# A change to a kernel

A Trainium2 kernel in raw Bass. Each change is traced through the code before it is run; then its result is given, and at the end why.

## The inputs

From the reference program:

~~~python
kernel_name = 'mk_metaformer_d1_conv_nchw256_0f2dba'
_drawn_inputs = setup_inputs
def setup_inputs(seed: int = 0):
    np.random.seed(seed)
    _w = jnp.asarray
    def _rec_inputs():
        import jax
        import jax.numpy as jnp
        _gk = jax.random.key(seed)
        x = -0.0009896 + 1 * jax.random.normal(jax.random.fold_in(_gk, 1), (2, 256, 56, 56), jnp.float32)
        return x
    x = _rec_inputs()
    def _L0_conv_setup():
        import jax, jax.numpy as jnp
        import numpy as np
        K = 7
        NH = 8
        def _window_start(L, k):
            i = jnp.arange(L)
            return jnp.clip(i - k // 2, 0, L - k)
        key = jax.random.key(seed)
        ks = jax.random.split(key, 5)
        B, C, H, W = (2, 256, 56, 56)
        return {'x': jax.random.normal(ks[0], (B, C, H, W), dtype=jnp.float32), 'w_qkv': jax.random.normal(ks[1], (3 * C, C), dtype=jnp.float32) * 0.02, 'b_qkv': jnp.zeros((3 * C,), dtype=jnp.float32), 'rpb': jax.random.normal(ks[2], (NH, 2 * K - 1, 2 * K - 1), dtype=jnp.float32) * 0.02, 'w_proj': jax.random.normal(ks[3], (C, C), dtype=jnp.float32) * 0.02, 'b_proj': jnp.zeros((C,), dtype=jnp.float32)}
    _L0_conv_all = _L0_conv_setup()
    _L0_conv_in = {k: v for k, v in _L0_conv_all.items() if k in ('w_qkv', 'b_qkv', 'rpb', 'w_proj', 'b_proj', )}
    del _L0_conv_all
    def _L0_ffn_setup():
        import jax, jax.numpy as jnp
        import numpy as np
        TOP_K = 2
        key = jax.random.key(seed)
        ks = jax.random.split(key, 4)
        B, L, D, H, E = (8, 4096, 256, 1024, 8)
        s = 0.02
        return {'x': jax.random.normal(ks[0], (B, L, D), jnp.float32), 'Wg': jax.random.normal(ks[1], (D, E), jnp.float32) * s, 'bg': jnp.zeros((E,), jnp.float32), 'W1': jax.random.normal(ks[2], (E, D, H), jnp.float32) * s, 'b1': jnp.zeros((E, H), jnp.float32), 'W2': jax.random.normal(ks[3], (E, H, D), jnp.float32) * s, 'b2': jnp.zeros((E, D), jnp.float32)}
    _L0_ffn_all = _L0_ffn_setup()
    _L0_ffn_in = {k: v for k, v in _L0_ffn_all.items() if k in ('Wg', 'bg', 'W1', 'b1', 'W2', 'b2', )}
    del _L0_ffn_all
    return {
        "x": x,
        "L0_conv_w_qkv": _L0_conv_in["w_qkv"],
        "L0_conv_b_qkv": _L0_conv_in["b_qkv"],
        "L0_conv_rpb": _L0_conv_in["rpb"],
        "L0_conv_w_proj": _L0_conv_in["w_proj"],
        "L0_conv_b_proj": _L0_conv_in["b_proj"],
        "L0_ffn_Wg": _L0_ffn_in["Wg"],
        "L0_ffn_bg": _L0_ffn_in["bg"],
        "L0_ffn_W1": _L0_ffn_in["W1"],
        "L0_ffn_b1": _L0_ffn_in["b1"],
        "L0_ffn_W2": _L0_ffn_in["W2"],
        "L0_ffn_b2": _L0_ffn_in["b2"],
    }
def setup_inputs(seed=0):
    import zlib
    import numpy as np
    out = dict(_drawn_inputs(seed))
    spreads = {'L0_conv_b_qkv': (0.0, 0.1),
     'L0_conv_b_proj': (0.0, 0.1),
     'L0_ffn_bg': (0.0, 0.1),
     'L0_ffn_b1': (0.0, 0.307),
     'L0_ffn_b2': (0.0, 0.1)}
    factors = {'L0_conv_w_qkv': 3.096, 'L0_conv_rpb': 28.237}
    for name, (base, spread) in spreads.items():
        noise = np.random.default_rng([zlib.crc32(name.encode()), seed]).standard_normal(out[name].shape)
        drawn = base * np.exp(spread * noise) if base else spread * noise
        out[name] = jnp.asarray(drawn.astype(out[name].dtype))
    for name, factor in factors.items():
        out[name] = (out[name] * factor).astype(out[name].dtype)
    return out
~~~

## The kernel

This version passes the check below. Parts that the changes do not touch are left out, as marked.

~~~python
import math
import concourse.bass as bass
from concourse import mybir
from contextlib import ExitStack
F32 = mybir.dt.float32
F16 = mybir.dt.float16
BF16 = mybir.dt.bfloat16
I32 = mybir.dt.int32
U32 = mybir.dt.uint32
ALU = mybir.AluOpType
ACT = mybir.ActivationFunctionType
AX = mybir.AxisListType
# ... lines 13 to 15 left out
NH, HD, WIN = 8, 32, 7
HALF = WIN // 2
QR, QC = 8, 8
TQ = QR * QC
QT = 112
HP = NH // 2
VW = 4 * HD + 2
VROW = HP * VW
KR, KCOL = QR + WIN - 1, QC + WIN - 1
KEYS = KR * KCOL
# ... lines 26 to 31 left out
KC_ROWS = KR // 2
CK = KC_ROWS * KCOL
MODC = 24
NEG = -30000.0
BIAS_R, BIAS_C = KR + HALF * 2, KCOL + HALF * 2
# ... lines 37 to 39 left out
HC = FH // 128
# ... lines 41 to 52 left out
WSCALE = 64.0
# ... lines 54 to 58 left out
def key_col(t):
    return min(max(QC * t - HALF, 0), W - KCOL)
def stage_a(nc, x, wqkv, bqk, brow, rpb, w1, ident, rpb_pad, rpb_cols, qk_hi, qk_lo, v_rows, bias, w1s):
    with ExitStack() as c:
        def sb(name, shape, dt):
            return c.enter_context(nc.sbuf_tensor(name, shape, dt))
# ... lines 65 to 68 left out
        w_hi = sb("a_w_hi", [128, KC, 3 * C], F16)
        w_lo = sb("a_w_lo", [128, KC, 3 * C], F16)
# ... lines 71 to 82 left out
        xt_hi = sb("a_xt_hi", [128, 2, KC, BAND], F16)
        xt_lo = sb("a_xt_lo", [128, 2, KC, BAND], F16)
        o_hi = sb("a_o_hi", [128, 2, 4, BAND], F16)
        o_lo = sb("a_o_lo", [128, 2, 4, BAND], F16)
        v_sb = sb("a_v", [QT, 2, TPG * HP, VW], F16)
# ... lines 88 to 103 left out
        hi_ok = sem("a_hi_ok")
# ... lines 105 to 133 left out
        with nc.Block() as block:
# ... lines 135 to 183 left out
            def _(dve):
# ... lines 185 to 199 left out
                def scale(s):
# ... lines 201 to 209 left out
                def low_half(s):
                    dve.wait_ge(hi_ok, 1)
                    dve.sem_inc(hi_ok, -1)
                    dve.tensor_tensor(xt_lo[:, s], ps_t[:, :, 0:BAND], xt_hi[:, s], ALU.subtract).then_inc(xt_ok, 1)
                def step(s, last):
# ... lines 215 to 218 left out
                    for m in range(4):
# ... lines 220 to 225 left out
                        if m == 0 and not last:
                            scale(1 - s)
# ... lines 228 to 257 left out
                scale(0)
# ... lines 259 to 273 left out
            def _(act):
# ... lines 275 to 277 left out
                def roots(s):
                    act.wait_ge(var_ok, 1)
                    act.sem_inc(var_ok, -1)
                    act.activation(sd[:, s, :], st2[:, s, :, 1], ACT.Sqrt, bias=eps[:, :]).then_inc(sd_ok, 1)
                def high_half(s):
                    act.wait_ge(t_ok, 1)
                    act.sem_inc(t_ok, -1)
                    act.copy(xt_hi[:, s], ps_t[:, :, 0:BAND]).then_inc(hi_ok, 1)
                def w1_high(s, e):
                    act.wait_ge(w1_ld[s], 16)
                    act.sem_inc(w1_ld[s], -16)
                    act.activation(w1_part(0, e, s), w1_in[:, s], ACT.Copy, scale=WSCALE)
                def w1_scaled(s):
                    act.activation(w1_in[:, s], w1_in[:, s], ACT.Copy, scale=WSCALE).then_inc(w1_hi, 1)
                def step(s, e, last):
# ... lines 293 to 296 left out
                    for m in range(4):
# ... lines 298 to 300 left out
                        else:
                            act.activation(kept(o_hi, s, m), chunk(ps_q, m), ACT.Identity,
                                           bias=b_qk[:, m:m + 1]).then_inc(qh_ok, 1)
# ... lines 304 to 322 left out
                        step(s, i + 1, False)
                step(0, E - 1, False)
                step(1, E - 1, True)
                for s in range(2):
                    act.wait_ge(stored_hi[s], 16)
                    act.wait_ge(stored_v[s], 16)
            @block.gpsimd
            def _(pool):
                def split_w1(s, e):
                    pool.wait_ge(w1_hi, 1)
                    pool.sem_inc(w1_hi, -1)
                    pool.tensor_tensor(w1_part(1, e, s), w1_in[:, s], w1_part(0, e, s), ALU.subtract).then_inc(w1_free, 1)
                pool.memset(pad[:, :, :], 0.0).then_inc(pad_step, 1)
                pool.wait_ge(pad_step, 1)
                pool.dma_start(pad[:, QR - 1:QR - 1 + RPB, QC - 1:QC - 1 + RPB], rpb).then_inc(pad_in, 16)
                pool.wait_ge(pad_in, 16)
                pool.dma_start(rpb_pad, pad[:, :, :]).then_inc(pad_in, 16)
                pool.wait_ge(pad_in, 32)
                for j in range(QC):
                    pool.dma_start(rpb_cols[j], rpb_pad[:, :, QC - 1 - j:QC - 1 - j + BIAS_C]).then_inc(pad_in, 16)
                for s in range(2):
                    split_w1(s, 0)
                pool.wait_ge(pad_in, 32 + 16 * QC)
                for i in range(QR):
                    for h in range(2):
                        pool.dma_start(bias[h * TQ + i * QC:h * TQ + (i + 1) * QC],
                                       rpb_cols[:, h * HP:(h + 1) * HP, QR - 1 - i:QR - 1 - i + BIAS_R, :]
                                       ).then_inc(pad_in, 16)
                with pool.Fori(0, GROUPS // 2) as i:
                    for s in range(2):
                        split_w1(s, i + 1)
                pool.wait_ge(pad_in, 32 + 16 * QC + 32 * QR)
            @block.tensor
            def _(pe):
                pe.wait_ge(ident_in, 16)
                parts = ((w_hi, xt_hi), (w_hi, xt_lo), (w_lo, xt_hi))
                def transposes(s):
                    pe.wait_ge(xn_ok, 1)
                    pe.sem_inc(xn_ok, -1)
                    for k in range(KC):
                        for t in range(TPG):
                            last = pe.transpose(ps_t[:, k, t * QT:(t + 1) * QT], xn[:, s, t, k * 128:(k + 1) * 128],
                                                id_a[0:QT, 0:QT])
                    last.then_inc(t_ok, 1)
                def step(s, last):
                    pe.wait_ge(xt_ok, 1)
                    pe.sem_inc(xt_ok, -1)
                    for m in range(4):
                        if m < 2:
                            pe.matmul(ps_q[:, m, 0:BAND], b_rows[:, m * 128:(m + 1) * 128], even[:, :], start=True, stop=False)
                        for n in range(3 * KC):
                            (w, xx), k = parts[n % 3], n // 3
                            mm = pe.matmul(ps_q[:, m, 0:BAND], w[:, k, m * 128:(m + 1) * 128], xx[:, s, k, :],
                                           start=n == 0 and m >= 2, stop=n == 3 * KC - 1)
                        mm.then_inc(q_ok, 1)
                    if not last:
                        transposes(1 - s)
                    pe.wait_ge(v_free, 1)
                    pe.sem_inc(v_free, -1)
                    for t in range(TPG):
                        out = ps_v[0:QT, t // 2, (t % 2) * C:(t % 2 + 1) * C]
                        pe.matmul(out, even[:, 0:QT], b_rows[:, C:2 * C], start=True, stop=False)
                        for n in range(3 * KC):
                            (w, xx), k = parts[n % 3], n // 3
                            mm = pe.matmul(out, xx[:, s, k, t * QT:(t + 1) * QT], w[:, k, 2 * C:3 * C],
                                           start=False, stop=n == 3 * KC - 1)
                        if t % 2:
                            mm.then_inc(v_ok, 1)
                transposes(0)
                pe.wait_ge(w_ok, 1)
                pe.wait_ge(even_ok, 1)
                with pe.Fori(0, GROUPS // 2 - 1):
                    for s in range(2):
                        step(s, False)
                step(0, False)
                step(1, True)
def stage_b(nc, qk_hi, qk_lo, v_rows, bias, q_mask, k_mask, ident16, attn):
    with ExitStack() as c:
        def sb(name, shape, dt):
            return c.enter_context(nc.sbuf_tensor(name, shape, dt))
# ... lines 403 to 408 stand in the diff
        q_st1 = sb("b_q1", [128, 2, HP, 2, BAND], F16)
        q_st2 = sb("b_q2", [96, 2, HP, 2, BAND], F16)
# ... lines 411 to 420 stand in the diff
        ps_p = c.enter_context(nc.psum_tensor("b_ps_p", [128, 2, 1024], F16))
        ps_o = c.enter_context(nc.psum_tensor("b_ps_o", [128, 2, 512], F32))
        ident_in = sem("b_ident_in")
        q_mask_in = sem("b_q_mask_in")
        band_in = [sem(f"b_band_in{i}") for i in range(2)]
        v_in = [sem(f"b_v_in{i}") for i in range(COLS)]
        clear = sem("b_clear")
        q_clear = sem("b_q_clear")
        s_ok = sem("b_s_ok")
        m_ok = sem("b_m_ok")
        p_ok = sem("b_p_ok")
        hi_ok = sem("b_hi_ok")
        lo_ok = sem("b_lo_ok")
        t_ok = sem("b_t_ok")
        pt_ok = sem("b_pt_ok")
        o_ok = sem("b_o_ok")
        norm = sem("b_norm")
        scaled = sem("b_scaled")
        o_free = sem("b_o_free")
        o_out = sem("b_o_out")
        v_free = sem("b_v_free")
        qk_used = sem("b_qk_used")
        stored = [sem(f"b_stored{i}") for i in range(COLS)]
        grid = attn.rearrange("(b h w) c -> b h w c", b=B, h=H)
        v_grid = v_rows.rearrange("(b h w) c -> b h w c", b=B, h=H)
        TP = 2 * COLS
# ... lines 447 to 454 stand in the diff
            return j // SPT if j is not None and j < STEPS and j % SPT == 0 else None
        with nc.Block() as block:
            @block.sync
            def _(sp):
                sp.dma_start(id_b[:, :], ident16).then_inc(ident_in, 16)
                k_rows = ((k_st1, 0, 0, qk_hi), (k_st1, 32, 0, qk_lo), (k_st1, 64, 1, qk_hi),
                          (k_st1, 96, 1, qk_lo), (k_st2, 0, 0, qk_hi), (k_st2, 32, 1, qk_hi))
                q_rows = ((q_st1, 0, 0, qk_hi), (q_st1, 32, 0, qk_hi), (q_st1, 64, 1, qk_hi),
                          (q_st1, 96, 1, qk_hi), (q_st2, 0, 0, qk_lo), (q_st2, 32, 1, qk_lo))
                def load_k(s, r0, rows):
                    for dst, row, h, src in rows:
                        sp.dma_start(dst[row:row + 32, s, :, :],
                                     src[:, 2 + h, bass.ds(s * H * W + r0 * W, KR * W)].rearrange("(h d) n -> d h n", d=HD)
                                     ).then_inc(band_in[s], 16)
                def load_q(s, r, rows):
                    for dst, row, h, src in rows:
                        sp.dma_start(dst[row:row + 32, s, :, h, :],
                                     src[:, h, bass.ds(s * H * W + r * BAND, BAND)].rearrange("(h d) n -> d h n", d=HD)
                                     ).then_inc(band_in[s], 16)
                def load_mask(s, r):
                    cls = 0 if r == 0 else (2 if r == BANDS - 1 else 1)
                    sp.dma_start(k_st2[64:96, s], k_mask[cls].rearrange("p (a n) -> p a n", a=1
                                                                       ).to_broadcast([32, HP, KR * W])
                                 ).then_inc(band_in[s], 16)
                def load_part(s, r, r0, part):
                    if part in (0, 1):
                        load_k(s, r0, k_rows[3 * part:3 * part + 3])
                    elif part in (2, 3):
                        load_q(s, r, q_rows[3 * part - 6:3 * part - 3])
                    elif isinstance(r, int):
                        load_mask(s, r)
                    else:
                        sp.sem_inc(band_in[s], 16)
                def load_v(s, t, r0):
                    for j in range(2):
                        sp.dma_start(v_st[:, t, j, :],
                                     v_grid[s, bass.ds(r0 + j * KC_ROWS, KC_ROWS), key_col(t):key_col(t) + KCOL, :]
                                     ).then_inc(v_in[t], 16)
                def pair(r, r0, r_next, r0_next):
                    for s in range(2):
                        for t in range(COLS):
                            n = s * COLS + t
                            sp.wait_ge(v_free, n + 1)
                            if s == 0:
                                load_v(1, t, r0)
                            elif r_next is not None:
                                load_v(0, t, r0_next)
                            if r_next is not None and 1 <= t <= 5:
                                if t == 1:
                                    sp.wait_ge(qk_used, s + 1)
                                load_part(s, r_next, r0_next, t - 1)
                    if r_next is not None:
                        sp.sem_inc(qk_used, -2)
                    sp.sem_inc(v_free, -TP)
                for part in (0, 1, 4):
                    load_part(0, 0, 0, part)
                sp.wait_ge(q_clear, 2)
                for part in (2, 3):
                    load_part(0, 0, 0, part)
                for s in range(2):
                    sp.dma_start(q_st2[64:96, s].rearrange("p a h n -> p (a h) n"),
                                 q_mask.rearrange("p (a n) -> p a n", a=1).to_broadcast([32, 2 * HP, BAND])
                                 ).then_inc(q_mask_in, 16)
                for t in range(COLS):
                    load_v(0, t, 0)
                for part in range(5):
                    load_part(1, 0, 0, part)
                pair(0, 0, 1, QR - HALF)
                with sp.Fori(1, BANDS - 2) as r:
                    pair(r, r * QR - HALF, r + 1, (r + 1) * QR - HALF)
                pair(BANDS - 2, (BANDS - 2) * QR - HALF, BANDS - 1, H - KR)
                pair(BANDS - 1, H - KR, None, None)
            @block.tensor
            def _(pe):
                pe.wait_ge(ident_in, 16)
                pe.wait_ge(clear, 1)
                pe.wait_ge(q_mask_in, 32)
                pe.sem_inc(o_free, 2)
                def scores(j):
                    s, t = j // SPS, j // SPT % COLS
                    if j % SPS == 0:
                        pe.wait_ge(band_in[s], 13 * 16)
                        pe.sem_inc(band_in[s], -13 * 16)
                    for u in range(2):
                        hp = 2 * (j % SPT) + u
                        for rows, q, k in ((128, q_st1, k_st1), (96, q_st2, k_st2)):
                            mm = pe.matmul(ps_s[:, j % 4, u * KEYS:(u + 1) * KEYS],
                                           q[0:rows, s, hp].rearrange("p h (q t) -> p t (h q)", t=COLS)[:, t, :],
                                           k[0:rows, s, hp, :].rearrange("p (r w) -> p r w", w=W
                                                                         )[:, :, key_col(t):key_col(t) + KCOL],
                                           start=q is q_st1, stop=q is q_st2)
                    mm.then_inc(s_ok, 1)
                    return j % SPS == SPS - 1
                def transposes(j):
                    for u in range(2):
                        for half in range(2):
# ... lines 551 to 557 stand in the diff
                    t = n % COLS
                    if j % SPT == 0:
                        pe.wait_ge(o_free, 1)
                        pe.sem_inc(o_free, -1)
                        pe.wait_ge(v_in[t], 32)
                        pe.sem_inc(v_in[t], -32)
                    for u in range(2):
                        hp = 2 * (j % SPT) + u
                        terms = [(m, half, part) for m in range(2) for half, part in ((0, 0), (0, 1), (1, 0))]
                        for i, (m, half, part) in enumerate(terms):
                            width = 2 * HD if part else PVW
                            at = hp * VW + part * PVW
                            last = pe.matmul(ps_o[:, n % 2, hp * PVW:hp * PVW + width], pt_sb[:, j % 4, 4 * u + 2 * half + m, :],
                                             v_st[:, t, m, at:at + width], start=i == 0, stop=i == len(terms) - 1)
                            if u == 0 and i == 0 and signal is not None:
                                last.then_inc(signal, 1)
                    if j % SPT == SPT - 1:
                        last.then_inc(o_ok, 1)
                def pair(first, last):
                    used = {q: 0 for q in (lo_ok, pt_ok)}
                    def take(q):
                        used[q] += 1
                        pe.wait_ge(q, used[q])
                    for k in range(STEPS + (V_LAG if last else 0)):
                        tr, va = (earlier(k, lag, first) for lag in (T_LAG, V_LAG))
                        if tr is not None and tr < STEPS:
                            take(lo_ok)
                        band_done = scores(k) if k < STEPS else False
                        if va is not None:
                            take(pt_ok)
                        if tr is not None and tr < STEPS:
                            transposes(tr)
                        if va is not None:
                            values(va, qk_used if band_done else None)
                    for q, n in used.items():
                        pe.sem_inc(q, -n)
                pair(True, False)
                with pe.Fori(1, BANDS - 1):
                    pair(False, False)
                pair(False, True)
            @block.vector
            def _(dve):
                dve.memset(q_st1[:, :, :, :, :].rearrange("p s a h n -> p (s a h n)").bitcast(F32), 0.0).then_inc(q_clear, 1)
                dve.memset(p16[:, :, :].rearrange("p a n -> p (a n)").bitcast(F32), 0.0).then_inc(clear, 1)
                def bias_and_max(j, u, off):
                    t, hp = j // SPT % COLS, 2 * (j % SPT) + u
# ... lines 604 to 613 stand in the diff
                    used = {q: 0 for q in (p_ok, o_ok, norm, scaled)}
                    def take(q):
                        used[q] += 1
                        dve.wait_ge(q, used[q])
# ... lines 618 to 624 stand in the diff
                        take(o_ok)
                        dve.reciprocal(inv[:, n % 2, :], heads(n)[:, :, 2 * HD]).then_inc(norm, 1)
                    def normalise(n):
                        dve.wait_ge(stored[n % COLS], 32)
                        dve.sem_inc(stored[n % COLS], -32)
                        take(norm)
                        for h in range(2):
                            lanes = slice(h * TQ, (h + 1) * TQ)
                            done = dve.tensor_tensor(
                                o_sb[lanes, n % COLS], heads(n)[lanes, :, h * HD:(h + 1) * HD],
                                inv[lanes, n % 2, :].rearrange("p (a b) -> p a b", b=1).to_broadcast([TQ, HP, HD]),
                                ALU.mult)
                        done.then_inc(scaled, 1)
                    def release():
                        take(scaled)
                        dve.sem_inc(o_out, 1)
                        dve.sem_inc(v_free, 1)
                        dve.sem_inc(o_free, 1)
                    for k in range(STEPS + (FREE_LAG + 1 if last else 0)):
                        if k < STEPS:
                            bias_and_max(k, 0, off)
                        if tile_of(earlier(k, FREE_LAG, first)) is not None:
                            release()
                        if k < STEPS:
                            bias_and_max(k, 1, off)
                        n, ca = tile_of(earlier(k, NORM_LAG, first)), earlier(k, CAST_LAG, first)
                        if n is not None:
                            invert(n)
                        if ca is not None and ca < STEPS:
                            cast(ca)
                        if n is not None:
                            normalise(n)
                    used[s_ok] = STEPS
                    for q, n in used.items():
                        dve.sem_inc(q, -n)
                pair(row_offset(0), True, False)
                with dve.Fori(1, BANDS - 1):
                    pair(row_offset(1), False, False)
                pair(row_offset(BANDS - 1), False, True)
                for t in range(COLS):
                    dve.wait_ge(stored[t], 32)
            @block.scalar
# ... lines 667 to 674 stand in the diff
                        act.sem_inc(o_out, -1)
                    s, t = n // COLS, n % COLS
                    act.dma_start(grid[s, bass.ds(r * QR, QR), t * QC:(t + 1) * QC, h * 128:(h + 1) * 128],
                                  o_sb[h * TQ:(h + 1) * TQ, t].rearrange("p a d -> p (a d)")
                                  ).then_inc(stored[t], 16)
                def pair(r, first, last):
                    used = 0
                    for k in range(STEPS + (STORE_LAG + 2 if last else 0)):
                        if k < STEPS:
                            for u in range(2):
                                exponential(k, u)
                        for h in range(2):
                            n = tile_of(earlier(k, STORE_LAG + h, first))
                            if n is not None:
                                store(r if k >= STORE_LAG + h else r - 1, n, h)
                        ev = earlier(k, EVAC_LAG, first)
                        if ev is not None and ev < STEPS:
                            used += 1
                            act.wait_ge(t_ok, used)
                            act.copy(pt_sb[:, ev % 4, :, :].rearrange("p m q -> p (m q)").bitcast(I32),
                                     ps_p[0:CK, ev % 2, :].bitcast(I32)).then_inc(pt_ok, 1)
                    act.sem_inc(m_ok, -2 * STEPS)
                    act.sem_inc(t_ok, -used)
                pair(0, True, False)
                with act.Fori(1, BANDS - 1) as r:
                    pair(r, False, False)
                pair(BANDS - 1, False, True)
            @block.gpsimd
            def _(pool):
                pool.memset(q_st2[:, :, :, :, :].rearrange("p s a h n -> p (s a h n)").bitcast(F32), 0.0).then_inc(q_clear, 1)
                def pair(first, last):
                    used = 0
                    for k in range(STEPS + (CAST_LAG if last else 0)):
                        j = earlier(k, CAST_LAG, first)
# ... lines 709 to 715 stand in the diff
                with pool.Fori(1, BANDS - 1):
                    pair(False, False)
                pair(False, True)
def stage_c(nc, x, attn, wproj, bproj, wg, bg, ident, w2, consts, tri, tok_no, tiles, b1, b2, ident16, x1_out, slots_dram,
            spare, carry, w2s, keep):
    with ExitStack() as c:
        def sb(name, shape, dt):
            return c.enter_context(nc.sbuf_tensor(name, shape, dt))
        def sem(name):
            return c.enter_context(nc.semaphore(name))
        id_c = sb("c_ident", [128, 128], F32)
        w_p = sb("c_w_p", [128, KC, C], F32)
        w_g = sb("c_w_g", [128, KC, E], F32)
        b_f = sb("c_b_f", [128, C], F32)
        b_part = sb("c_b_part", [128, C], BF16)
        b_rows = sb("c_b_rows", [128, C], BF16)
        even = sb("c_even", [128, 128], BF16)
        b_g = sb("c_b_g", [128, E], F32)
        eps = sb("c_eps", [128, 1], F32)
        cf = sb("c_consts", [128, C_CONSTS], F32)
        tri_sb = sb("c_tri", [128, 2, 128], BF16)
        tok_sb = sb("c_tok", [128, STEPS_C * GPS], I32)
        a_sb = sb("c_a", [128, 2, GPS, C], F32)
        x_sb = sb("c_x", [128, 2, GPS, C], F32)
        x1 = sb("c_x1", [128, 2, GPS, C], F32)
        xn = sb("c_xn", [128, 2, GPS, C], F32)
        xs = sb("c_xs", [128, XS_RING, GPS, ROW], I32)
        at = sb("c_at", [128, KC, GPS * 128], F32)
        xt = sb("c_xt", [128, KC, GPS * 128], F32)
        st6 = sb("c_st6", [128, GPS, 6], F32)
        st2 = sb("c_st2", [128, 2, GPS, 2], F32)
        sd = sb("c_sd", [128, 2, GPS], F32)
        rs = sb("c_rs", [128, 2, GPS], F32)
        shift = sb("c_shift", [128, 2, GPS], F32)
        top_i = sb("c_top_i", [128, GPS, 8], U32)
        hot = sb("c_hot", [128, 2, 2 * GPS + 1, E], BF16)
        pos = sb("c_pos", [128, 2 * GPS, E], F32)
        row_f = sb("c_row_f", [128, 2 * GPS], F32)
        slot = sb("c_slot", [128, XS_RING, 2 * GPS], I32)
        w_in = sb("c_w_in", [128, 2, WCH], F32)
        tc = sb("c_tiles", [1, T_CONSTS], F32)
        n_t = sb("c_n_t", [1, E], F32)
        cnt = sb("c_cnt", [1, E], F32)
        fill = sb("c_fill", [1, E, MAXT], F32)
        ones = sb("c_ones", [1, E], F32)
        n_end = sb("c_n_end", [1, E + 1], F32)
        first = sb("c_first", [1, E + 1], F32)
        jump = sb("c_jump", [1, E], F32)
        past = sb("c_past", [1, NT, E], F32)
        move = sb("c_move", [1, NT, E], F32)
        start = sb("c_start", [1, NT], F32)
        pad_no = sb("c_pad_no", [1, E], I32)
        expert_f = sb("c_expert_f", [1, NT], F32)
        ps_a = c.enter_context(nc.psum_tensor("c_ps_a", [128, KC, 512], F32))
        ps_p = c.enter_context(nc.psum_tensor("c_ps_p", [128, 2, 512], F32))
        ps_x = c.enter_context(nc.psum_tensor("c_ps_x", [128, KC, 512], F32))
        ps_g = c.enter_context(nc.psum_tensor("c_ps_g", [128, 512], F32))
        ps_r = c.enter_context(nc.psum_tensor("c_ps_r", [128, 512], F32))
        iota = cf[:, 0:E]
        base = cf[:, E:2 * E]
        xs16 = xs[:, :, :, :].bitcast(F16)
        xs_f = xs[:, :, :, :].bitcast(F32)
        at_expert = tc[0:1, 0:E + 1]
        tile_no = tc[0:1, E + 1:E + 1 + NT]
        full_at = tc[0:1, E + 1 + NT:E + 1 + NT + MAXT]
        w_ld = sem("c_w_ld")
        b_ld = sem("c_b_ld")
        k_in = sem("c_k_in")
        keep_in = sem("c_keep_in")
        spare_in = sem("c_spare_in")
        ready = sem("c_ready")
        a_in = [sem(f"c_a_in{i}") for i in range(2)]
        x_in = [sem(f"c_x_in{i}") for i in range(2)]
        a_tr = sem("c_a_tr")
        at_ok = sem("c_at_ok")
        p_ok = sem("c_p_ok")
        add_ok = sem("c_add_ok")
        own = sem("c_own")
        var_ok = sem("c_var_ok")
        sd_ok = sem("c_sd_ok")
# ... lines 796 to 799 left out
        hi_ok = sem("c_hi_ok")
# ... lines 801 to 824 left out
        with nc.Block() as block:
# ... lines 826 to 881 left out
            def _(pe):
# ... lines 883 to 892 left out
                def project(i):
# ... lines 894 to 901 left out
                    last.then_inc(p_ok, 1)
# ... lines 903 to 945 left out
            def _(act):
# ... lines 947 to 951 left out
                def roots(i):
                    act.wait_ge(var_ok, i + 1)
                    n = groups(i)
                    act.activation(sd[:, i % 2, 0:n], st2[:, i % 2, 0:n, 1], ACT.Sqrt, bias=eps[:, :]).then_inc(sd_ok, 1)
                def normalise(i):
# ... lines 957 to 959 left out
                    for g in range(groups(i)):
                        last = act.activation(xn[:, i % 2, g, :], x1[:, i % 2, g, :], ACT.Identity,
                                              bias=shift[:, i % 2, g:g + 1], scale=rs[:, i % 2, g:g + 1])
                    last.then_inc(xn_ok, 1)
                def high_half(i):
# ... lines 965 to 968 left out
                    act.copy(xs16[:, i % XS_RING, 0:n, 0:C], xn[:, i % 2, 0:n]).then_inc(hi_ok, 1)
# ... lines 970 to 973 left out
                def high_w2(p):
                    act.wait_ge(w2_ld[p % 2], 16 * (p // 2 + 1))
                    act.activation(w2_part(0, p), w_in[:, p % 2], ACT.Copy, scale=WSCALE).then_inc(w2_hi, 1)
# ... lines 977 to 1006 left out
            def _(dve):
# ... lines 1008 to 1025 left out
                def residual(i):
# ... lines 1027 to 1031 left out
                    dve.wait_ge(p_ok, i + 1)
# ... lines 1033 to 1080 left out
                def low_half(i):
                    r, n = i % XS_RING, groups(i)
                    dve.wait_ge(hi_ok, i + 1)
# ... lines 1084 to 1089 left out
                def tables():
# ... lines 1091 to 1100 left out
                    link(dve.scalar_tensor_tensor(first[:, :], n_end[:, :], -float(ST), at_expert, ALU.mult, ALU.add))
# ... lines 1102 to 1106 left out
                    link(dve.tensor_tensor(jump[:, :], first[:, 1:E + 1], first[:, 0:E], ALU.subtract))
# ... lines 1108 to 1142 left out
def stage_e(nc, slots_dram, out, w1s, w2s, keep):
    with ExitStack() as c:
        def sb(name, shape, dt):
            return c.enter_context(nc.sbuf_tensor(name, shape, dt))
# ... lines 1147 to 1152 left out
        xt = sb("e_xt", [128, 2, 2, 4, 128], F16)
        gf = sb("e_gf", [128, 4, ST], F32)
        g_hi = sb("e_g_hi", [128, 2, HC, ST], F16)
        g_lo = sb("e_g_lo", [128, 2, HC, ST], F16)
# ... lines 1157 to 1163 left out
        ps_x = c.enter_context(nc.psum_tensor("e_ps_x", [128, 2 * 4 * 128], F16))
        ps_h = c.enter_context(nc.psum_tensor("e_ps_h", [128, 4, 512], F32))
        ps_y = c.enter_context(nc.psum_tensor("e_ps_y", [128, 2, 512], F32))
        xg16 = xg[:, :, :, :].bitcast(F16)
# ... lines 1168 to 1174 left out
        hi_ok = sem("e_hi_ok")
# ... lines 1176 to 1185 left out
        with nc.Block() as block:
# ... lines 1187 to 1252 left out
            def _(pe):
# ... lines 1254 to 1261 left out
                def up(m, e, first):
# ... lines 1263 to 1265 left out
                    for hc in range(HC):
                        if not first or hc >= 4:
                            pe.wait_ge(gs_ok, hc - 3 + (0 if first else HC))
# ... lines 1269 to 1277 left out
                    if not first:
# ... lines 1279 to 1311 left out
            def _(act):
                with act.Fori(0, NT // 2) as i:
                    for j in range(2):
                        e = act.value_load(tile_expert[0:1, bass.ds(2 * i + j, 1)], min_val=0, max_val=E - 1)
                        for hc in range(HC):
                            act.wait_ge(h_ok, j * HC + hc + 1)
                            act.activation(gf[:, hc % 4, :], ps_h[:, hc % 4, 0:ST], ACT.Gelu,
                                           bias=b1_sb[:, bass.ds(e * HC + hc, 1)], scale=1.0 / WSCALE).then_inc(g_ok, 1)
                    act.sem_inc(h_ok, -2 * HC)
            @block.vector
            def _(dve):
# ... lines 1323 to 1333 left out
                def split(s):
                    for hc in range(HC):
                        dve.wait_ge(g_ok, hc + 1)
                        dve.tensor_copy(g_hi[:, s, hc, :], gf[:, hc % 4, :]).then_inc(hi_ok, 1)
                        dve.wait_ge(hi_ok, hc + 1)
# ... lines 1339 to 1341 left out
                    dve.sem_inc(hi_ok, -HC)
# ... lines 1343 to 1391 left out
def program(nc, t, out):
    def scratch(name, shape, dt):
        return nc.dram_tensor(name, shape, dt, kind="Internal").ap()
    qk_hi = scratch("qk_hi", [128, 4, TOKENS], F16)
    qk_lo = scratch("qk_lo", [128, 4, TOKENS], F16)
    v_rows = scratch("v_rows", [TOKENS, VROW], F16)
# ... lines 1398 to 1401 left out
    with ExitStack() as c:
        w1s = c.enter_context(nc.sbuf_tensor("w1s", [128, E, 2, EW], F16))
        with nc.sbuf_tensor("bias", [2 * TQ, HP, BIAS_R, BIAS_C], F32) as bias:
            stage_a(nc, t["x"], t["wqkv"], t["bqk"], t["brow"], t["rpb"], t["w1"], t["ident"], rpb_pad, rpb_cols,
                    qk_hi, qk_lo, v_rows, bias, w1s)
            stage_b(nc, qk_hi, qk_lo, v_rows, bias, t["q_mask"], t["k_mask"], t["ident16"], attn)
        w2s = c.enter_context(nc.sbuf_tensor("w2s", [128, E, 2, EW], F16))
        carry = c.enter_context(nc.sbuf_tensor("carry", [128, E], F32))
        keep = {n: c.enter_context(nc.sbuf_tensor(f"keep_{n}", shape, dt)) for n, shape, dt in (
            ("id", [128, 128], F16), ("b1", [128, E * HC], F32), ("b2", [128, E, C], F32),
# ... lines 1412 to 1456 left out
~~~

## The check

Each version is built for the chip and then run in the instruction-level simulator with its race detector on. The run must end, and the outputs must be finite and agree with the reference within bounds. A version can fail by a data race, a semaphore race, a deadlock, NaN or inf, wrong values, a read of memory that it has not written, or a refusal by the build. The simulator fills memory that was never written with NaN and refuses most reads of bytes that still belong to an earlier tile.

## Change 1, to the kernel above

~~~diff
--- before.py
+++ after.py
@@ -403,6 +403,7 @@
         def sem(name):
             return c.enter_context(nc.semaphore(name))
         K2 = 2 * KEYS
+        RING = 7
         LANES = 2 * TQ
         PVW = 2 * HD + 2
         id_b = sb("b_ident", [128, 128], F16)
@@ -411,10 +412,10 @@
         k_st1 = sb("b_k1", [128, 2, HP, KR * W], F16)
         k_st2 = sb("b_k2", [96, 2, HP, KR * W], F16)
         v_st = sb("b_v", [CK, COLS, 2, VROW], F16)
-        s_sb = sb("b_s", [LANES, 4, K2], F32)
-        p16 = sb("b_p16", [LANES, 4, 2 * K2 + 32], F16)
+        s_sb = sb("b_s", [LANES, RING, K2], F32)
+        p16 = sb("b_p16", [LANES, RING, 2 * K2 + 32], F16)
         pt_sb = sb("b_pt", [CK, 4, 8, LANES], F16)
-        neg_max = sb("b_neg_max", [LANES, 4, 2], F32)
+        neg_max = sb("b_neg_max", [LANES, RING, 2], F32)
         inv = sb("b_inv", [LANES, 2, HP], F32)
         o_sb = sb("b_o", [LANES, COLS, HP, HD], F32)
         ps_s = c.enter_context(nc.psum_tensor("b_ps_s", [128, 4, 512], F32))
@@ -447,8 +448,8 @@
         SPT = HP // 2
         SPS = COLS * SPT
         STEPS = TP * SPT
-        CAST_LAG, READ_LAG, T_LAG, EVAC_LAG, V_LAG = 1, 4, 4, 4, 6
-        NORM_LAG, FREE_LAG, STORE_LAG = 8, 9, 10
+        CAST_LAG, T_LAG, EVAC_LAG, V_LAG = 2, 6, 5, 8
+        NORM_LAG, FREE_LAG, STORE_LAG = 10, 11, 12
         def earlier(k, lag, first):
             return k - lag if k >= lag else (None if first else k - lag + STEPS)
         def tile_of(j):
@@ -551,7 +552,7 @@
                             for n in range(2):
                                 m = 4 * u + 2 * half + n
                                 last = pe.transpose(ps_p[:, j % 2, m * LANES:(m + 1) * LANES],
-                                                    p16[:, j % 4, half * K2 + u * KEYS + n * CK:][:, 0:128], id_b[:, :])
+                                                    p16[:, j % RING, half * K2 + u * KEYS + n * CK:][:, 0:128], id_b[:, :])
                     last.then_inc(t_ok, 1)
                 def values(j, signal=None):
                     n = j // SPT
@@ -604,10 +605,10 @@
                     y, xx = off + WIN - 1, key_col(t) - t * QC + WIN - 1
                     dve.wait_ge(s_ok, j + 1)
                     dve.tensor_tensor_reduce(
-                        out=s_sb[:, j % 4, u * KEYS:(u + 1) * KEYS].rearrange("p (r w) -> p r w", w=KCOL),
+                        out=s_sb[:, j % RING, u * KEYS:(u + 1) * KEYS].rearrange("p (r w) -> p r w", w=KCOL),
                         in0=ps_s[:, j % 4, u * KEYS:(u + 1) * KEYS].rearrange("p (r w) -> p r w", w=KCOL),
                         in1=bias[:, hp, y:y + KR, xx:xx + KCOL], scale=-1.0, scalar=3.0e38, op0=ALU.add, op1=ALU.min,
-                        accum_out=neg_max[:, j % 4, u:u + 1]).then_inc(m_ok, 1)
+                        accum_out=neg_max[:, j % RING, u:u + 1]).then_inc(m_ok, 1)
                 for t in range(COLS):
                     dve.sem_inc(stored[t], 32)
                 def pair(off, first, last):
@@ -618,7 +619,7 @@
                     def cast(j):
                         used[p_ok] += 2
                         dve.wait_ge(p_ok, used[p_ok])
-                        dve.tensor_copy(p16[:, j % 4, 0:K2], s_sb[:, j % 4, :]).then_inc(hi_ok, 1)
+                        dve.tensor_copy(p16[:, j % RING, 0:K2], s_sb[:, j % RING, :]).then_inc(hi_ok, 1)
                     def heads(n):
                         return ps_o[:, n % 2, 0:HP * PVW].rearrange("p (a d) -> p a d", d=PVW)
                     def invert(n):
@@ -667,8 +668,8 @@
             def _(act):
                 def exponential(j, u):
                     act.wait_ge(m_ok, 2 * j + u + 1)
-                    p = s_sb[:, j % 4, u * KEYS:(u + 1) * KEYS]
-                    act.activation(p, p, ACT.Exp, bias=neg_max[:, j % 4, u:u + 1], scale=-1.0).then_inc(p_ok, 1)
+                    p = s_sb[:, j % RING, u * KEYS:(u + 1) * KEYS]
+                    act.activation(p, p, ACT.Exp, bias=neg_max[:, j % RING, u:u + 1], scale=-1.0).then_inc(p_ok, 1)
                 def store(r, n, h):
                     if h == 0:
                         act.wait_ge(o_out, 1)
@@ -709,7 +710,7 @@
                         if j is not None and j < STEPS:
                             used += 1
                             pool.wait_ge(hi_ok, used)
-                            pool.tensor_tensor(p16[:, j % 4, K2:2 * K2], s_sb[:, j % 4, :], p16[:, j % 4, 0:K2],
+                            pool.tensor_tensor(p16[:, j % RING, K2:2 * K2], s_sb[:, j % RING, :], p16[:, j % RING, 0:K2],
                                                ALU.subtract).then_inc(lo_ok, 1)
                     pool.sem_inc(hi_ok, -used)
                 pair(True, False)
~~~

### Trace

1. The hunks, in order.
 - `RING = 7` is added.
 - `s_sb`, `p16` and `neg_max` go from 4 slots to 7; `ps_s` and `pt_sb` keep 4, `ps_p` keeps 2.
 - `READ_LAG` goes. CAST_LAG 1→2, T_LAG 4→6, EVAC_LAG 4→5, V_LAG 6→8, NORM/FREE/STORE 8/9/10→10/11/12.
 - Tensor transposes read `p16[:, j % RING]`.
 - `bias_and_max` writes `s_sb` and `neg_max` at `j % RING` and still reads `ps_s[:, j % 4]`.
 - `cast`, `exponential` and the gpsimd subtract use `j % RING`.

2. Do slot numbers survive a pair boundary? W = 56 and QC = 8 give COLS = 7, TP = 14, SPT = 2, STEPS = 28. 28 divides by 7, 4 and 2, so wrapped step numbers name the same slots. Closed. `READ_LAG` has no printed use in `stage_b`.

3. Space. Growth is 3·392·4 + 3·816·2 + 24 = 9,624 bytes per partition. `stage_b` comes to about 102,840 bytes, with w1s 65,536 and bias 6,400, near 174,800 against about 208 KiB. It fits. The memset covers all seven `p16` slots, 7·816 halves, an even count. The furthest transpose read starts at 392+196+98 = 686 and ends at 814, inside 816, so the padding it reads was written.

4. Is `s_sb` slot k%7 free when the Vector engine writes step k? Its last outside reader is the gpsimd subtract of k-7. In steady state `take(lo_ok)` stands before `scores(k)` and covers step k-6, and `bias_and_max` waits for `s_ok`. The subtract of k-7 is therefore complete. First reuse is k=7, where PE has taken lo_ok for step 1. `neg_max` is covered by `cast(k-7)`, which waited for both exponentials. Closed.

5. Is `p16` slot j%7 free for `cast(j)`? The Vector engine runs it at k=j+2, after s_ok for j+2. PE issued those scores after `transposes(j-5)`, and the Trainium skill says matmuls complete in program order, so transposes of j-7 are finished. In the tail, `cast(27)` follows s_ok of 27, after `transposes(20)`. The low half follows hi_ok. Closed.

6. EVAC_LAG 5 is below T_LAG 6: can this hang? Scalar at k waits for t_ok of k-5, which PE signals at k+1. PE there needs lo_ok of k-5, produced after Vector's k-3, and pt_ok of k-7, from Scalar's k-2. Its preceding `values(k-8)` may need o_free from the Vector release at k-1. None needs Scalar beyond k. At a pair end PE must enter the next pair and wait for band_in[0]; those loads need v_free up to 6, from the release at k=21, and qk_used 1, from k=13. No cycle.

7. `pt_sb` and `ps_p`. `evac(k-5)` overwrites the slot read by `values(k-9)`, run at PE's k-1, before the t_ok it waits for. `transposes(k-6)` overwrites `ps_p` last read by evac of k-8, exactly the step whose pt_ok was just taken. At first trips k=6,7 both slots are fresh. Closed.

8. Normalise, release, store. `invert` at k needs o_ok from `values(k-9)`, at PE's k-1. Release is one step after normalise, stores one and two after release. Last ranges reach 39 for Vector (tile 13 released at 37) and 41 for Scalar (last store at 39). The parity of 10, 11, 12 and 13 suits `tile_of`. No count drifts.

9. `ps_s` keeps four slots: who frees bank k%4 before `scores(k)` writes it? The earlier reader is `bias_and_max(k-4, 0/1)`. `scores` itself waits only for `band_in[s]`, when `j % SPS == 0`. Another guard is
 `if tr is not None and tr < STEPS: take(lo_ok)`.
 In steady state this covers step k-6, whose cast runs in Vector iteration k-4, after `bias_and_max(k-4, 1)`. The Trainium skill calls the Vector queue strict FIFO, and `normalise` likewise signals only on its last instruction, so the steady state appears covered, with no margin.

10. The first pair, by hand. `earlier(k, 6, True)` is None for k = 0..5. PE waits for ident, clear and q_mask_in, then:
 - k=0: band_in[0] ≥ 208, scores into slot 0.
 - k=1, 2, 3: slots 1, 2, 3, no wait.
 - k=4: tr = None, va = None (V_LAG 8), `4 % SPS` is not 0 with SPS = 14. `scores(4)` writes `ps_s[:, 0]` with no wait at all.
 - k=5: the same for slot 1.
 - k=6: the first `take(lo_ok)`, for step 0.
 With the old T_LAG of 4, k=4 took lo_ok of step 0, whose chain goes through `bias_and_max(0, ·)`. That guard is gone for k=4 and k=5.

11. Does something else order `scores(4)` after Vector's read of slot 0? Possible edges from Vector to PE are clear (the memset, before any bias read), q_clear through the loads (also earlier), lo_ok (first taken at k=6), pt_ok (first at k=8), o_free (PE adds 2 itself, first waited for in `values` at k=8) and v_free through the loads (first added to by the release at k=11). None follows the read. `s_ok` is counted upward and gives PE no back pressure. The write of k=4 and the read of step 0 touch the same bytes of the same bank with nothing between them.

12. Could timing hide it? PE issues four 196-column matmuls per step, while Vector makes two 196-element PSUM passes with a flush each. The Trainium skill also says that a TensorE write beside a Vector read in one bank and quadrant is a collision. Timing orders nothing for a race detector in any case.

13. Weighing. Rings, counts, space and the reversed evacuation lag close. The uncovered place is the first-pair prologue: `scores(4)` and `scores(5)` reuse `ps_s` banks 0 and 1 before any wait tied to their readers. This is missing on every schedule and is met at the start of `stage_b`, before any result could be compared. The forecast is a data race on `b_ps_s`; wrong values would be the secondary effect.

Verdict before the run: it fails with a data race (chance of passing: 4 in 100).

### Result

The version failed with a data race.

~~~text
PsumBankConflict: PSUM bank conflict (core 0): DVE READ(b_ps_s) and the earlier PE WRITE(b_ps_s) both use PSUM bank 0, partitions 0-31, and nothing orders them: the earlier instruction is PE instruction #888 and engine DVE is only synchronized with PE instructions through #872.
Prior Instruction I-1406 :  PE Matmult out=[dt.float32@b_ps_s_set+196:[[2048, 128], [1, 196]]] in=[dt.float16@b_k2_set+797:[[6272, 96], [56, 14], [1, 14]], dt.float16@b_q2_set+898:[[7168, 96], [7, 128]]] start_tensor_calc=False stop_tensor_calc=True tile_size=(128, 128) tile_position=(0, 0)  update:S[b_s_ok]++1
Current Instruction I-3774 : DVE TENSOR_TENSOR_REDUCE_ADD_MIN wait:S[b_s_ok]>=1 out=[dt.float32@b_s_set:[[2744, 128], [1, 196]], dt.float32@b_neg_max_set:[[14, 128], [1, 1]]] in=[dt.float32@b_ps_s_set:[[2048, 128], [1, 196]], dt.float32@bias_set+126:[[1600, 128], [20, 14], [1, 14]], 300000000000000000000000000000000000000, -1] isa_opcode=175 verify=True op_name=TENSOR_TENSOR_REDUCE_ADD_MIN rd1_en=True subdim=0 shape=CustomDveShape.STT imm2=0.0 row=1 perf_max=0 stateful=False 
~~~

## Trying a fix

Steps 10 and 11 found it. `b_ps_s_set+196`, bank 0, is the u=1 half of slot 0. Offset 797 is 784 + 13, so the PE write belongs to `scores(4)`. PE #888 is four steps of four matmuls past #872, to which `b_s_ok` >= 1 synchronizes the DVE read of step 0.

~~~diff
--- before.py
+++ after.py
@@ -584,4 +584,6 @@
                         if tr is not None and tr < STEPS:
                             take(lo_ok)
+                        if first and k == 4:
+                            pe.wait_ge(lo_ok, 1)
                         band_done = scores(k) if k < STEPS else False
                         if va is not None:
~~~

`lo_ok` of step 0 follows `cast(0)`, which Vector runs after both bias reads of steps 0, 1 and 2. The wait at k=4 thus covers slots 0 and 1, for k=5 too, and the counted takes start at k=6. `used` is untouched, so no count drifts. `cast(0)` needs scores only through step 2, so no deadlock arises. The remaining risk is the steady state's zero margin, or another fault hidden behind this one. Chance of passing: 88 in 100.

The patched version passed the check.

The pass confirms that an ordered edge before `scores(4)` removes the conflict, and that the steady state holds in the simulator; the patched version was not run on a chip. The patch cures the fault. The wait also takes in Scalar's exponentials, `cast(0)` and the gpsimd subtract of step 0, more than the bank needs. Rings and lags stay.

## Why change 1 failed

A reader in a PSUM ring gives the writer no back pressure unless the writer waits on something that follows the read. For `ps_s` that was `take(lo_ok)`, which guards only once `earlier(k, T_LAG, first)` is not None. With T_LAG 4, equal to the ring's four slots, the first take fell at k=4, the first reuse.

A chip lacks the ordering too; whether the accesses overlap there was not tried.

The trace in hindsight. The forecast was right. Step 10 decided it by running the first pair by hand, and step 11 went through other edges from Vector to PE. Recounted: the 9,624 and 102,840 byte sums, STEPS = 28, releases ending at 37 and stores at 39. Step 9 left the steady state as "appears covered, with no margin"; the cast of k-6 does run in Vector iteration k-4, and the pass of the patched version settles that doubt for the simulator, along with the ring and deadlock checks in steps 4 to 8. In step 3 the 65,536 bytes for w1s rest on `EW`, whose definition is left out.

To carry over. When a pipeline lag grows past the depth of a ring that it also guards, in PSUM or in SBUF, run the first trips by hand: where the writer has no lag of its own, like `scores(k)`, steps at or after the ring depth but before the new lag reuse a slot without that guard, and need another ordered edge from the reader. For the steady state, check that what the later guard waits for still follows the read of the slot.
